# A change to a kernel

A Trainium2 kernel in raw Bass. Each change is traced through the code before it is run; then its result is given, and at the end why.

## The inputs

From the reference program:

~~~python
kernel_name = 'mk_cond_resid_d4_seqx_r2_4bebe5'
~~~

The reference program's inputs, by name, type and shape:

~~~text
x: float32 [32, 128, 2048]
cond_128: float32 [32, 128]
fside_S_0: float32 [128]
L0_cond_W0: float32 [128, 128]
L0_cond_b0: float32 [128]
L0_cond_W1: float32 [128, 128]
L0_cond_b1: float32 [128]
L0_cond_W2: float32 [128, 8]
L0_cond_b2: float32 [8]
L0_cond_weight: float32 [8, 128, 128, 1]
L0_cond_bias_k: float32 [8, 128]
L1_cond_weight: float32 [128, 32, 9]
L1_cond_c_weight: float32 [128, 128]
L2_cond_W0: float32 [128, 128]
L2_cond_b0: float32 [128]
L2_cond_W1: float32 [128, 128]
L2_cond_b1: float32 [128]
L2_cond_W2: float32 [128, 8]
L2_cond_b2: float32 [8]
L2_cond_weight: float32 [8, 128, 128, 1]
L2_cond_bias_k: float32 [8, 128]
L3_cond_W0: float32 [128, 128]
L3_cond_b0: float32 [128]
L3_cond_W1: float32 [128, 128]
L3_cond_b1: float32 [128]
L3_cond_W2: float32 [128, 8]
L3_cond_b2: float32 [8]
L3_cond_weight: float32 [8, 128, 128, 1]
L3_cond_bias_k: float32 [8, 128]
~~~

## The kernel

This version passes the check below. Parts that the changes do not touch are left out, as marked.

~~~python
import itertools
from contextlib import ExitStack
import concourse.bass as bass
from concourse import mybir
F32 = mybir.dt.float32
F32R = mybir.dt.float32r
ALU = mybir.AluOpType
ACT = mybir.ActivationFunctionType
AX_X = mybir.AxisListType.X
P = 128
B = 32
L = 2048
K = 8
PH = 4
G = 4
CG = P // G
T = L // PH
TAPS = 9
SHIFTS = 3
TAPMATS = SHIFTS * PH
NL = 3
OG = 16
NOG = P // OG
HO = OG // 2
HALF_ROWS = P // 2
ROUND = 2
ROUNDS = NOG // ROUND
MIXES = NL * ROUNDS
DMA = 16
PAIR = 2
QUAD = 4
HALVES = 2
PER = PH // HALVES
YBUFS = 4
CONV_A = 18
LAG = 3
LAST_WAIT = 5
# ... lines 38 to 41 left out
N_ONES = N_B2 + K
NB = NL * B
NET_COLS = N_ONES + NB
def half_rows(h):
    return slice(HALF_ROWS * h, HALF_ROWS * (h + 1))
def rows(g):
    return slice(CG * g, CG * (g + 1))
def wait(eng, semaphore, value):
    if value > 0:
        eng.wait_ge(semaphore, value)
def cond_resid_kernel(nc, x, net, consts, mix, bias, conv, c_weight, w3, out):
    with ExitStack() as ctx:
        def sb(name, shape, dt=F32):
            return ctx.enter_context(nc.sbuf_tensor(name, shape, dt))
        def sem(name):
            return ctx.enter_context(nc.semaphore(name))
        def two(name, shape, dt=F32):
            return [sb(f"{name}{j}", shape, dt) for j in range(2)]
        x_sb = two("x_sb", [P, G, T])
        x_hi = two("x_hi", [P, PER, T], F32R)
# ... lines 62 to 71 left out
        a0_rep = sb("a0_rep", [P, 2, G, PAIR, P])
# ... lines 73 to 81 left out
        eye_sb, diagonal_sb = consts_sb[:, 0:P], consts_sb[:, P:P + OG]
        mask_sb = consts_sb[:, P + OG:P + OG + HO]
        fside_sb, eye32_sb = consts_sb[:, P + OG + HO:P + OG + HO + G], consts_sb[:, P + OG + HO + G:]
        a0_dram = nc.dram_tensor("a0_pairs", [B // PAIR, P, PAIR * P], F32).ap()
        m_dram = nc.dram_tensor("m_pairs", [B // PAIR, P, PAIR * P], F32).ap()
        conv_f = sb("conv_f", [P, TAPMATS, P])
        cw_sb = sb("cw_sb", [P, G, P])
        bias_sb = sb("bias_sb", [K, NL, P])
        att3_sb = sb("att3_sb", [P, B])
        hid0 = sb("hid0", [P, NL, B])
        hid1 = sb("hid1", [P, NL, B])
        lmax = sb("lmax", [NB, 1])
        lsub = sb("lsub", [NB, K])
        lexp = sb("lexp", [NB, K])
        lsum = sb("lsum", [NB, 1])
        linv = sb("linv", [NB, 1])
        exps = sb("exps", [NB, 2, K, HO])
        inverses = sb("inverses", [NB, NB])
        att_hi = sb("att_hi", [P, NL, B], F32R)
        att_t = sb("att_t", [K, NL, B])
        c2_att = sb("c2_att", [P, NOG, B])
        def by_og(flat, at):
            return flat[:, at:at + NOG * P].rearrange("p (g m) -> p g m", g=NOG)
        m_flat = m_all[:].rearrange("p n m -> p (n m)")
        mix_f = [by_og(m_flat, NOG * P * n) for n in range(NL)]
        mix_diagonal = [m_flat[:, NOG * P * n:NOG * P * n + NOG * (P + OG)].rearrange(
            "p (g m) -> p g m", g=NOG)[:, :, 0:OG] for n in range(NL)]
        bias2_rows = by_og(a0_rep[:].rearrange("p s g k m -> p (s g k m)"), NOG * P)[0:K]
        rep_flat = m_rep[:].rearrange("p s g k m -> p (s g k m)")
        net_sb = rep_flat[:, 0:NET_COLS]
        w3_sb = by_og(rep_flat, NOG * P)
        x2_flat = [[b[:].rearrange("p g t -> p (g t)") for b in pair] for pair in (x2_hi, x2_lo)]
        mix_parts = [[by_og(x2_flat[half][n // 2], NOG * P * (n % 2)) for half in range(2)] for n in range(NL)]
        def by_batch(flat, at):
            return flat[:, at:at + B * HO].rearrange("p (b o) -> p b o", b=B)
        spread = [[by_batch(b[:].rearrange("p j m -> p (j m)"), 0) for b in (conv_hi, conv_lo)]]
        spread += [[by_batch(x2_flat[half][1], NOG * P + B * HO * n) for half in range(2)] for n in range(NL - 1)]
# ... lines 119 to 125 left out
        def banks(name, n):
            return ctx.enter_context(nc.psum_tensor(name, [P, n, T], F32))
        cv_ps = banks("cv_ps", G)
        aux_ps = banks("aux_ps", G)
        net_loaded = sem("net_loaded")
        net2_loaded = sem("net2_loaded")
        consts_loaded = sem("consts_loaded")
        mix_loaded = [sem(f"mix_loaded{n}") for n in range(NL)]
        bias_loaded = sem("bias_loaded")
        conv_loaded = sem("conv_loaded")
        e_loaded = sem("e_loaded")
        x_loaded = [sem(f"x_loaded{j}") for j in range(2)]
        x_first = [sem(f"x_first{j}") for j in range(2)]
        a0_rep_loaded = [sem(f"a0_rep_loaded{j}") for j in range(2)]
        m_rep_loaded = [sem(f"m_rep_loaded{j}") for j in range(2)]
        stored = [sem(f"stored{j}") for j in range(YBUFS)]
# ... lines 142 to 149 left out
        exp_done = sem("exp_done")
        exps_ready = sem("exps_ready")
        linv_made = sem("linv_made")
        inverses_made = sem("inverses_made")
        att_made = sem("att_made")
        att_split = sem("att_split")
        att3_ready = sem("att3_ready")
        att_t_made = sem("att_t_made")
        att_t_ready = sem("att_t_ready")
        spread_hi = [sem(f"spread_hi{n}") for n in range(NL)]
        spread_lo = [sem(f"spread_lo{n}") for n in range(NL)]
        mix_split = [sem(f"mix_split{n}") for n in range(NL)]
        mix_made = sem("mix_made")
        mix_eyed = [sem(f"mix_eyed{n}") for n in range(NL)]
        mix_out_v = sem("mix_out_v")
        mix_out_a = sem("mix_out_a")
        c_made = sem("c_made")
        bias_out = sem("bias_out")
        c2_att_ready = sem("c2_att_ready")
        e_made = sem("e_made")
# ... lines 170 to 176 left out
        x_hi_done = sem("x_hi_done")
        x_lo_done = sem("x_lo_done")
        l0_done = sem("l0_done")
# ... lines 180 to 188 left out
        RING = len(prep_ps)
        MIX_RING = 3
        def mix_bank(n, half):
            return (*prep_ps, aux_ps[:, 2, :], aux_ps[:, 3, :])[2 * (n % MIX_RING) + half]
        def mix_columns(n, half):
            layer, j = n // ROUNDS, ROUND * OG * (n % ROUNDS)
            to = a0_all if layer == 0 else a23_all[layer - 1]
            return to[:, :, j:j + ROUND * OG].rearrange("p b (g h o) -> p h g b o", g=ROUND, h=2)[:, half]
        h_ps = [[cv_ps[:, h, 0:B]] + [aux_ps[:, 2 * h + n, 0:B] for n in range(NL - 1)] for h in range(2)]
        logits_ps = cv_ps[:, 2, 0:K]
        d_ps = aux_ps[:, 1, 128:128 + G * B].rearrange("p (g n) -> p g n", g=G)
        c2_ps = aux_ps[:, 3, 256:256 + NOG * B].rearrange("p (g n) -> p g n", g=NOG)
        c0_ps = aux_ps[:, 1, 256:256 + B]
        att_ps = aux_ps[:, 0, 0:NB].rearrange("p (n b) -> p n b", b=B)
        att_lo_ps = aux_ps[:, 0, 128:128 + NB].rearrange("p (n b) -> p n b", b=B)
        att_t_ps = aux_ps[0:K, 1, 0:NB].rearrange("k (n b) -> k n b", b=B)
        QUAD_RING = RING - 1
        e_ps = prep_ps[QUAD_RING][:, 0:B]
        block = ctx.enter_context(nc.Block())
        @block.sync
        def _(sp):
            def load_half(n, h):
                sp.dma_start(x_sb[n % 2][:, PER * h:PER * (h + 1)],
                             x[n, :, PER * h:PER * (h + 1), :]).then_inc(x_first[h], DMA)
            def load(n):
                wait(sp, x_lo_done, HALVES * (n - 1))
                sp.dma_start(x_sb[n % 2][:], x[n]).then_inc(x_loaded[n % 2], DMA)
            def save(src, scratch, first, last, saved):
                sp.dma_start(scratch[first:last].rearrange("q p x -> p q x"),
                             src[:, PAIR * first:PAIR * last, :].rearrange("p (q n) m -> p q (n m)",
                                                                           n=PAIR)).then_inc(saved, DMA)
            def replicate(scratch, dst, loaded, pair, phases):
                for p in phases:
                    sp.dma_start(dst[rows(p), pair % 2].rearrange("c g n m -> c g (n m)"),
                                 scratch[pair].rearrange("(g c) x -> c g x", g=G)).then_inc(loaded[pair % 2], DMA)
            def replicate_a0(pair, phases):
                if pair < B // PAIR:
                    sp.wait_ge(a0_saved[min(pair, 1)], DMA)
                    wait(sp, a0_split, 2 * PAIR * (pair - 1))
                    replicate(a0_dram, a0_rep, a0_rep_loaded, pair, phases)
            def replicate_m(pair, phases):
                if pair < B // PAIR:
                    sp.wait_ge(m_saved[min(PAIR * pair // QUAD, 1)], DMA)
                    wait(sp, m_split, 2 * PAIR * (pair - 1))
                    replicate(m_dram, m_rep, m_rep_loaded, pair, phases)
            def store_last(p):
                k = HALVES * (B - 1) + p // PER
                if p % 2 == 0:
                    sp.wait_ge(y_out, PH * (B - 1) + p // 2 + 1)
                else:
                    sp.wait_ge(last_out, p // 2 + 1)
                sp.dma_start(out[B - 1, :, p, :], y_all[:, k % YBUFS, p % PER]).then_inc(stored[k % YBUFS], DMA)
            def store(n, h):
                k = HALVES * n + h
                sp.wait_ge(y_out, PH * n + PER * (h + 1))
                sp.dma_start(out[n, :, PER * h:PER * (h + 1), :], y_all[:, k % YBUFS]).then_inc(stored[k % YBUFS], DMA)
            sp.dma_start(net_sb[:, :N_W1], net[:, :N_W1]).then_inc(net_loaded, DMA)
            sp.dma_start(net_sb[:, N_W1:], net[:, N_W1:]).then_inc(net2_loaded, DMA)
            sp.dma_start(mix_f[0], mix[:, 0]).then_inc(mix_loaded[0], DMA)
            sp.dma_start(consts_sb[:], consts).then_inc(consts_loaded, DMA)
            for n in range(1, NL):
                sp.dma_start(mix_f[n], mix[:, n]).then_inc(mix_loaded[n], DMA)
            sp.dma_start(cw_sb[:], c_weight).then_inc(bias_loaded, DMA)
            sp.dma_start(bias_sb[:], bias[:, :NL * P].rearrange("k (n m) -> k n m", n=NL)).then_inc(bias_loaded, DMA)
            load_half(0, 0)
            load_half(0, 1)
            sp.dma_start(conv_f[:], conv).then_inc(conv_loaded, DMA)
            sp.dma_start(bias2_rows, bias[:, NL * P:].rearrange("k (g m) -> k g m", g=NOG)).then_inc(e_loaded, DMA)
            sp.dma_start(w3_sb, w3).then_inc(e_loaded, DMA)
            load(1)
            sp.wait_ge(mix_out_v, ROUNDS)
            sp.wait_ge(mix_out_a, ROUNDS)
            save(a0_all, a0_dram, 0, 1, a0_saved[0])
            replicate_a0(0, range(PH))
            save(a0_all, a0_dram, 1, B // PAIR, a0_saved[1])
            load(2)
            sp.wait_ge(c_made, 1)
            replicate_a0(1, range(PH))
            sp.wait_ge(m_out, 1)
            save(m_all, m_dram, 0, QUAD // PAIR, m_saved[0])
            sp.wait_ge(e_made, 1)
            sp.wait_ge(bias_out, 2)
            replicate_m(0, range(PH))
            load(3)
            sp.wait_ge(m_out, B // QUAD)
            save(m_all, m_dram, QUAD // PAIR, B // PAIR, m_saved[1])
            for n in range(B):
# ... lines 276 to 289 left out
        def _(pe):
            def hidden(layer, n):
                pe.wait_ge(net2_loaded if layer else net_loaded, DMA)
                if layer:
                    pe.wait_ge(gelus[0], n + 1)
                w, a = (w1_sb[:, n, :], hid0[:, n, :]) if layer else (w0_sb[:, n, :], cond_sb)
                pe.matmul(h_ps[layer][n], w, a, start=True, stop=True).then_inc(h_made[layer], 1)
            def logits():
                pe.matmul(logits_ps[0:NB], ones_sb, b2_sb, start=True, stop=False, skip_group_check=True)
                for n in range(NL):
                    pe.wait_ge(gelus[1], n + 1)
                    mm = pe.matmul(logits_ps[rows(n)], hid1[:, n, :], w2_sb[:, n, :], start=False, stop=True,
                                   skip_group_check=True)
                mm.then_inc(logits_made, 1)
            def attention():
                pe.wait_ge(exps_ready, 1)
                pe.wait_ge(inverses_made, 1)
                pe.matmul(att_ps.rearrange("p n b -> p (n b)"), exps[:].rearrange("q h k o -> q (h k o)"),
                          inverses[:], start=True, stop=True).then_inc(att_made, 1)
                pe.matmul(att_t_ps.rearrange("k n b -> k (n b)"), lexp[:], inverses[:], start=True,
                          stop=True).then_inc(att_t_made, 1)
            def warm(n):
                for _ in range(n):
                    pe.matmul(prep_ps[RING - 1][:, 0:P], w0_sb[:, 0, :], w0_sb[:, 1, :], start=True, stop=True)
            def bias_d():
                pe.wait_ge(bias_loaded, 2 * DMA)
                pe.wait_ge(att_t_ready, 1)
                for g in range(G):
                    pe.matmul(d_ps[:, g, :], cw_sb[:, g, :], cond_sb, start=True, stop=True)
            def mixture(n):
                layer, j = n // ROUNDS, n % ROUNDS
                wait(pe, mix_out_v, n + 1 - MIX_RING)
                wait(pe, mix_out_a, n + 1 - MIX_RING)
                (w_hi, w_lo), (a_hi, a_lo) = mix_parts[layer], spread[layer]
                for k, (w, a) in enumerate(((w_hi, a_hi), (w_lo, a_hi), (w_hi, a_lo))):
                    if j == 0:
                        pe.wait_ge(mix_split[layer], min(k, 1) + 1)
                        pe.wait_ge((spread_hi, spread_lo)[k // 2][layer], 1)
                    for i in range(ROUND):
                        for h in range(2):
                            mm = pe.matmul(mix_bank(n, h)[:, B * HO * i:B * HO * (i + 1)],
                                           w[half_rows(h), ROUND * j + i, :],
                                           a[half_rows(h)].rearrange("p b o -> p (b o)"), start=(k == 0 and i == 0),
                                           stop=(k == 2), skip_group_check=True)
                mm.then_inc(mix_made, 1)
            def quad_product(m):
                if m == 0:
                    pe.wait_ge(mix_out_v, MIXES)
                    pe.wait_ge(mix_out_a, MIXES)
                wait(pe, m_out, m + 1 - QUAD_RING)
                for k in range(QUAD):
                    n = QUAD * m + k
                    mm = pe.matmul(prep_ps[m % QUAD_RING][:, P * k:P * (k + 1)], a23_all[0][:, n, :],
                                   a23_all[1][:, n, :], start=True, stop=True)
                mm.then_inc(m_made, 1)
            def bias_0():
                pe.matmul(c0_ps, bias_sb[:, 0, :], att_t[:, 0, :], start=True, stop=True)
            def bias_2(groups):
                pe.wait_ge(e_loaded, 2 * DMA)
                for g in groups:
                    mm = pe.matmul(c2_ps[:, g, :], bias2_rows[:, g, :], att_t[:, 1, :], start=True, stop=True)
                return mm
            def bias_e(groups):
                if 0 in groups:
                    pe.wait_ge(c2_att_ready, 1)
                    for n in range(1, NL):
                        pe.matmul(e_ps, bias_sb[:, n, :], att_t[:, n, :], start=(n == 1), stop=False)
                for g in groups:
                    mm = pe.matmul(e_ps, w3_sb[:, g, :], c2_att[:, g, :], start=False, stop=(g == NOG - 1))
                return mm
            def layer0_steps(n, p):
                if n == 0 and p == 0:
                    pe.wait_ge(spread_lo[NL - 1], 1)
                    pe.wait_ge(att_t_ready, 1)
                    pe.wait_ge(c2_att_ready, 1)
                    pe.wait_ge(bias_out, 2)
                pe.wait_ge(a0_split, 2 * (n + 1))
                wait(pe, y_out, PH * (n - 3) + p + 1)
                i, steps = 0, 3 * G
                for g in range(G):
                    h = g // PER
                    if g % PER == 0:
                        pe.wait_ge(x_lo_done, HALVES * n + h + 1)
                    for w, a in ((a0_hi, x_hi), (a0_lo, x_hi), (a0_hi, x_lo)):
                        mm = pe.matmul(aux_ps[:, p, :], w[n % 2][rows(p), g, :], a[h][rows(p), g % PER, :],
                                       start=(i == 0), stop=(i == steps - 1))
                        i += 1
                        if i == steps:
                            mm.then_inc(l0_done, 1)
                        yield
# ... lines 380 to 397 left out
            def out_bank(n, p):
                return (cv_ps if n == B - 1 else aux_ps)[:, p, :]
# ... lines 400 to 415 left out
            def lane(g):
                for _ in range(LAG * g):
                    yield
                for n in range(B - 1):
                    yield from layer0_steps(n + 1, g)
                    conv = conv_steps(n, g)
                    if 0 < n < B - 2:
                        yield from itertools.islice(conv, CONV_A)
                        yield from out_steps(n - 1, g)
                    yield from conv
                yield from out_steps(B - 3, g)
                yield from conv_steps(B - 1, g)
                yield from out_steps(B - 2, g)
                for _ in range(LAST_WAIT - LAG * g):
                    yield
                yield from out_steps(B - 1, g)
            def in_turn(quads):
                while sum([next(q, True) is None for q in quads]):
                    pass
            for n in range(NL):
                hidden(0, n)
            for n in range(NL):
                hidden(1, n)
            logits()
            warm(4)
            attention()
            for n in range(MIXES):
                mixture(n)
            bias_d()
            bias_0()
            quad_product(0)
            bias_2(range(0, 4))
            quad_product(1)
            bias_2(range(4, NOG)).then_inc(c_made, 1)
            quad_product(2)
            quad_product(3)
            in_turn([layer0_steps(0, p) for p in range(PH)])
            quad_product(4)
            bias_e(range(0, 4))
            quad_product(5)
            bias_e(range(4, NOG)).then_inc(e_made, 1)
            quad_product(6)
            quad_product(7)
            in_turn([lane(g) for g in range(G)])
        @block.scalar
        def _(act):
            def gelu(layer, n):
                bias, to = ((b0_sb, hid0), (b1_sb, hid1))[layer]
                act.wait_ge(h_made[layer], n + 1)
                nc.scalar.activation(to[:, n, :], h_ps[layer][n], ACT.Gelu, bias=bias[:, n:n + 1]).then_inc(gelus[layer], 1)
            def mix_evacuate(n):
                act.wait_ge(mix_made, n + 1)
                nc.scalar.activation(mix_columns(n, 1),
                                     mix_bank(n, 1).rearrange("p (g b o) -> p g b o", g=ROUND, b=B),
                                     ACT.Identity).then_inc(mix_out_a, 1)
            for layer in range(2):
                for n in range(NL):
                    gelu(layer, n)
            act.wait_ge(logits_less_max, 1)
            nc.scalar.activation(lexp[:], lsub[:], ACT.Exp).then_inc(exp_done, 1)
            act.wait_ge(exp_done, 1)
            nc.scalar.activation(exps[:], lexp[:].unsqueeze(1).unsqueeze(3).to_broadcast([NB, 2, K, HO]),
                                 ACT.Identity).then_inc(exps_ready, 1)
            act.wait_ge(consts_loaded, DMA)
            act.wait_ge(linv_made, 1)
            nc.scalar.activation(inverses[:], eye_sb[0:NB, 0:NB], ACT.Identity,
                                 scale=linv[:]).then_inc(inverses_made, 1)
            def split_x_hi(h):
                act.wait_ge(x_first[h], DMA)
                nc.scalar.activation(x_hi[h][:], x_sb[0][:, PER * h:PER * (h + 1)], ACT.Identity).then_inc(x_hi_done, 1)
            def split_mix_hi(n):
                act.wait_ge(mix_eyed[n], 1)
                nc.scalar.activation(mix_parts[n][0], mix_f[n], ACT.Identity).then_inc(mix_split[n], 1)
            def x1_out(n):
                for p in range(PH):
                    act.wait_ge(l0_done, PH * n + p + 1)
                    nc.scalar.activation(x1_hi[n % 2][:, p, 1:T + 1], aux_ps[:, p, :], ACT.Identity,
                                         bias=c0_all[:, n:n + 1]).then_inc(x1_hi_done, 1)
            def x2_out(n):
                for g in range(G):
                    act.wait_ge(conv_done, PH * n + g + 1)
                    nc.scalar.activation(x2_hi[n % 2][:, g, :], cv_ps[:, g, :], ACT.Identity,
                                         bias=d_all[:, n, g:g + 1]).then_inc(x2_hi_done, 1)
            def evacuate_y(n, phases=range(PH)):
                for p in phases:
                    k = HALVES * n + p // PER
                    if p % PER == 0:
                        wait(act, stored[k % YBUFS], DMA * (k // YBUFS))
                    act.wait_ge(y_done, PH * n + p + 1)
                    bank = cv_ps if n == B - 1 else aux_ps
                    nc.scalar.activation(y_all[:, k % YBUFS, p % PER, :], bank[:, p, :], ACT.Identity,
                                         bias=e_all[:, n:n + 1]).then_inc(y_out, 1)
            def m_evacuate(m):
                act.wait_ge(m_made, m + 1)
                nc.scalar.activation(m_all[:, QUAD * m:QUAD * (m + 1), :].rearrange("p n m -> p (n m)"),
                                     prep_ps[m % QUAD_RING], ACT.Identity).then_inc(m_out, 1)
            split_mix_hi(1)
            split_mix_hi(2)
            for n in range(MIXES):
                mix_evacuate(n)
            split_x_hi(0)
            split_x_hi(1)
            for m in range(4):
                m_evacuate(m)
            act.wait_ge(bias_out, 2)
            x1_out(0)
            for m in range(4, B // QUAD):
                m_evacuate(m)
            for n in range(B):
                if 0 < n:
                    x2_out(n - 1)
                if n + 1 < B:
                    x1_out(n + 1)
                if n == 1:
                    act.wait_ge(e_out, 1)
                if 0 < n < B - 2:
                    evacuate_y(n - 1)
            evacuate_y(B - 3)
            x2_out(B - 1)
            evacuate_y(B - 2)
            evacuate_y(B - 1, range(0, PH, 2))
        @block.gpsimd
        def _(pool):
            for j in range(2):
                for buf in (x1_hi[j], x1_lo[j]):
                    nc.gpsimd.memset(buf[:, :, 0:T + 2:T + 1].bitcast(F32), 0.0).then_inc(zero_cols, 1)
            def add_identity(n):
                pool.wait_ge(mix_loaded[n], DMA)
                nc.gpsimd.tensor_tensor(mix_diagonal[n], mix_diagonal[n],
                                        diagonal_sb.unsqueeze(1).to_broadcast([P, NOG, OG]),
                                        ALU.add).then_inc(mix_eyed[n], 1)
            def split_mix_lo(n):
                pool.wait_ge(mix_eyed[n], 1)
                pool.wait_ge(mix_split[n], 1)
                nc.gpsimd.tensor_tensor(mix_parts[n][1], mix_f[n], mix_parts[n][0].bitcast(F32),
                                        ALU.subtract).then_inc(mix_split[n], 1)
            def split_a0(n):
                pair = n // PAIR
                src = a0_rep[:, pair % 2, :, n % PAIR, :]
                pool.wait_ge(a0_rep_loaded[pair % 2], DMA * PH * (pair // 2 + 1))
                wait(pool, l0_done, PH * (n - 1))
                nc.gpsimd.tensor_copy(a0_hi[n % 2][:], src).then_inc(a0_split, 1)
                pool.wait_ge(a0_split, 2 * n + 1)
                nc.gpsimd.tensor_tensor(a0_lo[n % 2][:], src, a0_hi[n % 2][:].bitcast(F32),
                                        ALU.subtract).then_inc(a0_split, 1)
            def split_m(n):
                pair = n // PAIR
                src = m_rep[:, pair % 2, :, n % PAIR, :]
                pool.wait_ge(m_rep_loaded[pair % 2], DMA * PH * (pair // 2 + 1))
                wait(pool, y_done, PH * (n - 1))
                nc.gpsimd.tensor_copy(m_hi[n % 2][:], src).then_inc(m_split, 1)
                pool.wait_ge(m_split, 2 * n + 1)
                nc.gpsimd.tensor_tensor(m_lo[n % 2][:], src, m_hi[n % 2][:].bitcast(F32),
                                        ALU.subtract).then_inc(m_split, 1)
            pool.wait_ge(consts_loaded, DMA)
            add_identity(0)
            add_identity(1)
            split_mix_lo(0)
            add_identity(2)
            split_mix_lo(1)
            split_mix_lo(2)
            pool.wait_ge(conv_loaded, DMA)
            for q in range(PH):
                centre = conv_f[:, PH + q, rows(q)]
                nc.gpsimd.tensor_tensor(centre, centre, eye32_sb, ALU.add).then_inc(pool_chain, 1)
            pool.wait_ge(pool_chain, PH)
            pool.wait_ge(mix_made, ROUNDS)
            nc.gpsimd.tensor_copy(conv_hi[:], conv_f[:]).then_inc(conv_split, 1)
            pool.wait_ge(conv_split, 1)
            nc.gpsimd.tensor_tensor(conv_lo[:], conv_f[:], conv_hi[:].bitcast(F32), ALU.subtract).then_inc(conv_split, 1)
            split_a0(0)
            split_a0(1)
            for n in range(B):
                if n + 2 < B:
                    split_a0(n + 2)
                split_m(n)
        @block.vector
        def _(dve):
            steps = [0]
            def after(ins):
                steps[0] += 1
                ins.then_inc(chain, 1)
                dve.wait_ge(chain, steps[0])
            def mix_evacuate(n):
                dve.wait_ge(mix_made, n + 1)
                nc.vector.tensor_copy(mix_columns(n, 0),
                                      mix_bank(n, 0).rearrange("p (g b o) -> p g b o", g=ROUND,
                                                               b=B)).then_inc(mix_out_v, 1)
            def split_x_lo(n, h):
                dve.wait_ge(x_hi_done, HALVES * n + h + 1)
                nc.vector.tensor_tensor(x_lo[h][:], x_sb[n % 2][:, PER * h:PER * (h + 1)], x_hi[h][:].bitcast(F32),
                                        ALU.subtract).then_inc(x_lo_done, 1)
            def split_x(n, h):
                dve.wait_ge(x_loaded[n % 2], DMA * ((n + 1) // 2 if n % 2 else n // 2))
                wait(dve, l0_done, PH * n)
                nc.vector.tensor_copy(x_hi[h][:], x_sb[n % 2][:, PER * h:PER * (h + 1)]).then_inc(x_hi_done, 1)
                split_x_lo(n, h)
            def x1_out(n):
                for p in range(PH):
                    dve.wait_ge(x1_hi_done, PH * n + p + 1)
                    nc.vector.scalar_tensor_tensor(x1_lo[n % 2][:, p, 1:T + 1], aux_ps[:, p, :], c0_all[:, n:n + 1],
                                                   x1_hi[n % 2][:, p, 1:T + 1].bitcast(F32), ALU.add,
                                                   ALU.subtract).then_inc(x1_lo_done, 1)
            def x2_out(n):
                for g in range(G):
                    dve.wait_ge(x2_hi_done, PH * n + g + 1)
                    nc.vector.scalar_tensor_tensor(x2_lo[n % 2][:, g, :], cv_ps[:, g, :], d_all[:, n, g:g + 1],
                                                   x2_hi[n % 2][:, g, :].bitcast(F32), ALU.add,
                                                   ALU.subtract).then_inc(x2_lo_done, 1)
            def spread_part(layer, half):
                src = (att_ps, att_lo_ps)[half][:, layer, :]
                nc.vector.tensor_tensor(spread[layer][half], src.unsqueeze(2).to_broadcast([P, B, HO]),
                                        mask_sb.unsqueeze(1).to_broadcast([P, B, HO]),
                                        ALU.mult).then_inc((spread_hi, spread_lo)[half][layer], 1)
            dve.wait_ge(mix_eyed[0], 1)
            nc.vector.tensor_copy(mix_parts[0][0], mix_f[0]).then_inc(mix_split[0], 1)
            dve.wait_ge(logits_made, 1)
            after(nc.vector.tensor_reduce(lmax[:], logits_ps[0:NB], AX_X, ALU.max))
            nc.vector.tensor_tensor(lsub[:], logits_ps[0:NB], lmax[:].to_broadcast([NB, K]),
                                    ALU.subtract).then_inc(logits_less_max, 1)
            dve.wait_ge(exp_done, 1)
            after(nc.vector.tensor_reduce(lsum[:], lexp[:], AX_X, ALU.add))
            nc.vector.reciprocal(linv[:], lsum[:]).then_inc(linv_made, 1)
            dve.wait_ge(consts_loaded, DMA)
            dve.wait_ge(att_made, 1)
            spread_part(0, 0)
            nc.vector.tensor_copy(att_hi[:], att_ps).then_inc(att_split, 1)
            dve.wait_ge(att_split, 1)
            nc.vector.tensor_tensor(att_lo_ps, att_ps, att_hi[:].bitcast(F32), ALU.subtract).then_inc(att_split, 1)
            dve.wait_ge(att_split, 2)
            spread_part(0, 1)
            spread_part(1, 0)
            spread_part(1, 1)
            nc.vector.tensor_copy(att3_sb[:], att_ps[:, 2, :]).then_inc(att3_ready, 1)
            dve.wait_ge(att_t_made, 1)
            nc.vector.tensor_copy(att_t[:], att_t_ps).then_inc(att_t_ready, 1)
            mix_evacuate(0)
            spread_part(2, 0)
            mix_evacuate(1)
            spread_part(2, 1)
            for n in range(2, MIXES):
                mix_evacuate(n)
            split_x_lo(0, 0)
            split_x_lo(0, 1)
            dve.wait_ge(c_made, 1)
            nc.vector.tensor_copy(c0_all[:], c0_ps).then_inc(bias_out, 1)
            nc.vector.tensor_tensor(d_all[:].rearrange("p n g -> p g n"), d_ps,
                                    fside_sb.unsqueeze(2).to_broadcast([P, G, B]), ALU.add).then_inc(bias_out, 1)
            dve.wait_ge(att3_ready, 1)
            nc.vector.tensor_tensor(c2_att[:], c2_ps, att3_sb[:].unsqueeze(1).to_broadcast([P, NOG, B]),
                                    ALU.mult).then_inc(c2_att_ready, 1)
            dve.wait_ge(bias_out, 2)
            x1_out(0)
            split_x(1, 0)
            split_x(1, 1)
            dve.wait_ge(e_made, 1)
            nc.vector.tensor_copy(e_all[:], e_ps).then_inc(e_out, 1)
            for n in range(B + 1):
                if 0 < n:
                    x2_out(n - 1)
                if n + 1 < B:
# ... lines 677 to 680 left out
            for p in range(1, PH, 2):
                k = HALVES * (B - 1) + p // PER
                dve.wait_ge(stored[k % YBUFS], DMA * (k // YBUFS))
                dve.wait_ge(y_done, PH * (B - 1) + p + 1)
                nc.vector.tensor_scalar(y_all[:, k % YBUFS, p % PER, :], cv_ps[:, p, :], e_all[:, B - 1:B], None,
                                        ALU.add).then_inc(last_out, 1)
_INS = ["x", "net", "consts", "mix", "bias", "conv", "c_weight", "w3"]
def kernel(**inputs):
# ... lines 689 to 693 left out
    def stack(name, axis):
        return np.stack([a[f"{n}_cond_{name}"] for n in layers], axis=axis)
# ... lines 696 to 703 left out
    def by_phase(m):
        m = m.reshape(m.shape[0], G, 1, CG)
        return np.broadcast_to(m, (m.shape[0], G, PH, CG)).reshape(m.shape[0], G, P)
    def by_columns(m):
        return m.reshape(K, NOG, 2, HO, P).transpose(2, 0, 3, 1, 4).reshape(P, NOG, P)
    w = [a[f"{n}_cond_weight"][..., 0] for n in layers]
    laid = {
# ... lines 711 to 715 left out
                                               np.zeros((P - NL, K + NB), np.float32)])], axis=1),
        "consts": np.concatenate([np.eye(P, dtype=np.float32), np.eye(OG, dtype=np.float32).reshape(2, 1, HO, OG).repeat(K, 1).reshape(P, OG),
                                  np.tile(np.eye(HO, dtype=np.float32), (2 * K, 1)),
                                  by_phase(a["fside_S_0"].reshape(1, P))[0].T,
                                  np.tile(np.eye(CG, dtype=np.float32), (G, 1))], axis=1),
        "mix": np.stack([by_columns(w[0]), by_columns(w[1].transpose(0, 2, 1)), by_columns(w[2])], axis=1),
        "bias": np.concatenate([stack("bias_k", 1).reshape(K, NL * P), np.broadcast_to(
            a["L2_cond_bias_k"].reshape(K, NOG, 2, 1, HO), (K, NOG, 2, K, HO)).reshape(K, NOG * P)], axis=1),
        "w3": by_columns(w[2].transpose(0, 2, 1)),
        "conv": conv.reshape(P, TAPMATS, P),
        "c_weight": by_phase(a["L1_cond_c_weight"].T),
    }
    nc = bacc.Bacc("TRN2", target_bir_lowering=False, num_devices=1)
    arrays, args = {}, []
    for name in _INS:
        v = np.ascontiguousarray(laid[name])
        arrays[f"in_{name}_dram"] = v
        args.append(nc.dram_tensor(f"in_{name}_dram", v.shape, mybir.dt.from_np(v.dtype), kind="ExternalInput").ap())
    args.append(nc.dram_tensor("out_dram", (B, P, PH, T), F32, kind="ExternalOutput").ap())
# ... lines 735 to 738 left out
~~~

## The check

Each version is built for the chip and then run in the instruction-level simulator with its race detector on. The run must end, and the outputs must be finite and agree with the reference within bounds. A version can fail by a data race, a semaphore race, a deadlock, NaN or inf, wrong values, a read of memory that it has not written, or a refusal by the build. The simulator fills memory that was never written with NaN and refuses most reads of bytes that still belong to an earlier tile.

## Change 1, to the kernel above

~~~diff
--- before.py
+++ after.py
@@ -87,7 +87,8 @@
         conv_f = sb("conv_f", [P, TAPMATS, P])
         cw_sb = sb("cw_sb", [P, G, P])
         bias_sb = sb("bias_sb", [K, NL, P])
-        att3_sb = sb("att3_sb", [P, B])
+        att3_diag = sb("att3_diag", [K, K, B])
+        ones_k = sb("ones_k", [K, P])
         hid0 = sb("hid0", [P, NL, B])
         hid1 = sb("hid1", [P, NL, B])
         lmax = sb("lmax", [NB, 1])
@@ -99,17 +100,17 @@
         inverses = sb("inverses", [NB, NB])
         att_hi = sb("att_hi", [P, NL, B], F32R)
         att_t = sb("att_t", [K, NL, B])
-        c2_att = sb("c2_att", [P, NOG, B])
+        c2_sb = sb("c2_sb", [P, B])
+        c2_att = sb("c2_att", [P, K, B])
         def by_og(flat, at):
             return flat[:, at:at + NOG * P].rearrange("p (g m) -> p g m", g=NOG)
         m_flat = m_all[:].rearrange("p n m -> p (n m)")
         mix_f = [by_og(m_flat, NOG * P * n) for n in range(NL)]
         mix_diagonal = [m_flat[:, NOG * P * n:NOG * P * n + NOG * (P + OG)].rearrange(
             "p (g m) -> p g m", g=NOG)[:, :, 0:OG] for n in range(NL)]
-        bias2_rows = by_og(a0_rep[:].rearrange("p s g k m -> p (s g k m)"), NOG * P)[0:K]
         rep_flat = m_rep[:].rearrange("p s g k m -> p (s g k m)")
         net_sb = rep_flat[:, 0:NET_COLS]
-        w3_sb = by_og(rep_flat, NOG * P)
+        w3_sb = rep_flat[:, K * P:2 * K * P].rearrange("p (k m) -> p k m", k=K)
         x2_flat = [[b[:].rearrange("p g t -> p (g t)") for b in pair] for pair in (x2_hi, x2_lo)]
         mix_parts = [[by_og(x2_flat[half][n // 2], NOG * P * (n % 2)) for half in range(2)] for n in range(NL)]
         def by_batch(flat, at):
@@ -153,7 +154,8 @@
         inverses_made = sem("inverses_made")
         att_made = sem("att_made")
         att_split = sem("att_split")
-        att3_ready = sem("att3_ready")
+        ones_set = sem("ones_set")
+        att3_diag_ready = sem("att3_diag_ready")
         att_t_made = sem("att_t_made")
         att_t_ready = sem("att_t_ready")
         spread_hi = [sem(f"spread_hi{n}") for n in range(NL)]
@@ -197,7 +199,8 @@
         h_ps = [[cv_ps[:, h, 0:B]] + [aux_ps[:, 2 * h + n, 0:B] for n in range(NL - 1)] for h in range(2)]
         logits_ps = cv_ps[:, 2, 0:K]
         d_ps = aux_ps[:, 1, 128:128 + G * B].rearrange("p (g n) -> p g n", g=G)
-        c2_ps = aux_ps[:, 3, 256:256 + NOG * B].rearrange("p (g n) -> p g n", g=NOG)
+        c2_ps = aux_ps[:, 1, 256 + B:256 + 2 * B]
+        att3_ps = aux_ps[:, 0, 256:256 + K * B].rearrange("p (k n) -> p k n", k=K)
         c0_ps = aux_ps[:, 1, 256:256 + B]
         att_ps = aux_ps[:, 0, 0:NB].rearrange("p (n b) -> p n b", b=B)
         att_lo_ps = aux_ps[:, 0, 128:128 + NB].rearrange("p (n b) -> p n b", b=B)
@@ -246,15 +249,14 @@
             sp.dma_start(net_sb[:, N_W1:], net[:, N_W1:]).then_inc(net2_loaded, DMA)
             sp.dma_start(mix_f[0], mix[:, 0]).then_inc(mix_loaded[0], DMA)
             sp.dma_start(consts_sb[:], consts).then_inc(consts_loaded, DMA)
+            sp.dma_start(cw_sb[:], c_weight).then_inc(bias_loaded, DMA)
             for n in range(1, NL):
                 sp.dma_start(mix_f[n], mix[:, n]).then_inc(mix_loaded[n], DMA)
-            sp.dma_start(cw_sb[:], c_weight).then_inc(bias_loaded, DMA)
-            sp.dma_start(bias_sb[:], bias[:, :NL * P].rearrange("k (n m) -> k n m", n=NL)).then_inc(bias_loaded, DMA)
+            sp.dma_start(bias_sb[:], bias.rearrange("k (n m) -> k n m", n=NL)).then_inc(bias_loaded, DMA)
             load_half(0, 0)
             load_half(0, 1)
             sp.dma_start(conv_f[:], conv).then_inc(conv_loaded, DMA)
-            sp.dma_start(bias2_rows, bias[:, NL * P:].rearrange("k (g m) -> k g m", g=NOG)).then_inc(e_loaded, DMA)
-            sp.dma_start(w3_sb, w3).then_inc(e_loaded, DMA)
+            sp.dma_start(w3_sb, w3.rearrange("p (k m) -> p k m", k=K)).then_inc(e_loaded, DMA)
             load(1)
             sp.wait_ge(mix_out_v, ROUNDS)
             sp.wait_ge(mix_out_a, ROUNDS)
@@ -262,7 +264,6 @@
             replicate_a0(0, range(PH))
             save(a0_all, a0_dram, 1, B // PAIR, a0_saved[1])
             load(2)
-            sp.wait_ge(c_made, 1)
             replicate_a0(1, range(PH))
             sp.wait_ge(m_out, 1)
             save(m_all, m_dram, 0, QUAD // PAIR, m_saved[0])
@@ -312,8 +313,7 @@
                 for _ in range(n):
                     pe.matmul(prep_ps[RING - 1][:, 0:P], w0_sb[:, 0, :], w0_sb[:, 1, :], start=True, stop=True)
             def bias_d():
-                pe.wait_ge(bias_loaded, 2 * DMA)
-                pe.wait_ge(att_t_ready, 1)
+                pe.wait_ge(bias_loaded, DMA)
                 for g in range(G):
                     pe.matmul(d_ps[:, g, :], cw_sb[:, g, :], cond_sb, start=True, stop=True)
             def mixture(n):
@@ -342,20 +342,22 @@
                     mm = pe.matmul(prep_ps[m % QUAD_RING][:, P * k:P * (k + 1)], a23_all[0][:, n, :],
                                    a23_all[1][:, n, :], start=True, stop=True)
                 mm.then_inc(m_made, 1)
-            def bias_0():
+            def biases():
+                pe.wait_ge(bias_loaded, 2 * DMA)
+                pe.wait_ge(ones_set, 1)
+                pe.wait_ge(att3_diag_ready, 1)
                 pe.matmul(c0_ps, bias_sb[:, 0, :], att_t[:, 0, :], start=True, stop=True)
-            def bias_2(groups):
-                pe.wait_ge(e_loaded, 2 * DMA)
-                for g in groups:
-                    mm = pe.matmul(c2_ps[:, g, :], bias2_rows[:, g, :], att_t[:, 1, :], start=True, stop=True)
-                return mm
-            def bias_e(groups):
-                if 0 in groups:
+                pe.matmul(att3_ps.rearrange("p k n -> p (k n)"), ones_k[:], att3_diag[:].rearrange("j k n -> j (k n)"),
+                          start=True, stop=True)
+                pe.matmul(c2_ps, bias_sb[:, 1, :], att_t[:, 1, :], start=True, stop=True).then_inc(c_made, 1)
+            def bias_e(options):
+                if 0 in options:
+                    pe.wait_ge(e_loaded, DMA)
                     pe.wait_ge(c2_att_ready, 1)
                     for n in range(1, NL):
                         pe.matmul(e_ps, bias_sb[:, n, :], att_t[:, n, :], start=(n == 1), stop=False)
-                for g in groups:
-                    mm = pe.matmul(e_ps, w3_sb[:, g, :], c2_att[:, g, :], start=False, stop=(g == NOG - 1))
+                for k in options:
+                    mm = pe.matmul(e_ps, w3_sb[:, k, :], c2_att[:, k, :], start=False, stop=(k == K - 1))
                 return mm
             def layer0_steps(n, p):
                 if n == 0 and p == 0:
@@ -437,23 +439,19 @@
             for n in range(NL):
                 hidden(1, n)
             logits()
-            warm(4)
+            warm(2)
+            bias_d()
+            warm(1)
             attention()
             for n in range(MIXES):
                 mixture(n)
-            bias_d()
-            bias_0()
-            quad_product(0)
-            bias_2(range(0, 4))
-            quad_product(1)
-            bias_2(range(4, NOG)).then_inc(c_made, 1)
-            quad_product(2)
-            quad_product(3)
+            biases()
+            for m in range(5):
+                quad_product(m)
+            bias_e(range(0, 4))
             in_turn([layer0_steps(0, p) for p in range(PH)])
-            quad_product(4)
-            bias_e(range(0, 4))
             quad_product(5)
-            bias_e(range(4, NOG)).then_inc(e_made, 1)
+            bias_e(range(4, K)).then_inc(e_made, 1)
             quad_product(6)
             quad_product(7)
             in_turn([lane(g) for g in range(G)])
@@ -480,9 +478,11 @@
             act.wait_ge(linv_made, 1)
             nc.scalar.activation(inverses[:], eye_sb[0:NB, 0:NB], ACT.Identity,
                                  scale=linv[:]).then_inc(inverses_made, 1)
-            def split_x_hi(h):
-                act.wait_ge(x_first[h], DMA)
-                nc.scalar.activation(x_hi[h][:], x_sb[0][:, PER * h:PER * (h + 1)], ACT.Identity).then_inc(x_hi_done, 1)
+            def split_x_hi(n, h):
+                act.wait_ge((x_loaded[1] if n else x_first[h]), DMA)
+                wait(act, l0_done, PH * n)
+                wait(act, x_hi_done, (HALVES * n + h) * n)
+                nc.scalar.activation(x_hi[h][:], x_sb[n][:, PER * h:PER * (h + 1)], ACT.Identity).then_inc(x_hi_done, 1)
             def split_mix_hi(n):
                 act.wait_ge(mix_eyed[n], 1)
                 nc.scalar.activation(mix_parts[n][0], mix_f[n], ACT.Identity).then_inc(mix_split[n], 1)
@@ -513,13 +513,14 @@
             split_mix_hi(2)
             for n in range(MIXES):
                 mix_evacuate(n)
-            split_x_hi(0)
-            split_x_hi(1)
-            for m in range(4):
+            split_x_hi(0, 0)
+            split_x_hi(0, 1)
+            for m in range(5):
                 m_evacuate(m)
             act.wait_ge(bias_out, 2)
             x1_out(0)
-            for m in range(4, B // QUAD):
+            split_x_hi(1, 1)
+            for m in range(5, B // QUAD):
                 m_evacuate(m)
             for n in range(B):
                 if 0 < n:
@@ -536,6 +537,7 @@
             evacuate_y(B - 1, range(0, PH, 2))
         @block.gpsimd
         def _(pool):
+            nc.gpsimd.memset(ones_k[:], 1.0).then_inc(ones_set, 1)
             for j in range(2):
                 for buf in (x1_hi[j], x1_lo[j]):
                     nc.gpsimd.memset(buf[:, :, 0:T + 2:T + 1].bitcast(F32), 0.0).then_inc(zero_cols, 1)
@@ -569,8 +571,8 @@
                                         ALU.subtract).then_inc(m_split, 1)
             pool.wait_ge(consts_loaded, DMA)
             add_identity(0)
+            split_mix_lo(0)
             add_identity(1)
-            split_mix_lo(0)
             add_identity(2)
             split_mix_lo(1)
             split_mix_lo(2)
@@ -610,8 +612,8 @@
                 wait(dve, l0_done, PH * n)
                 nc.vector.tensor_copy(x_hi[h][:], x_sb[n % 2][:, PER * h:PER * (h + 1)]).then_inc(x_hi_done, 1)
                 split_x_lo(n, h)
-            def x1_out(n):
-                for p in range(PH):
+            def x1_out(n, phases=range(PH)):
+                for p in phases:
                     dve.wait_ge(x1_hi_done, PH * n + p + 1)
                     nc.vector.scalar_tensor_tensor(x1_lo[n % 2][:, p, 1:T + 1], aux_ps[:, p, :], c0_all[:, n:n + 1],
                                                    x1_hi[n % 2][:, p, 1:T + 1].bitcast(F32), ALU.add,
@@ -627,12 +629,12 @@
                 nc.vector.tensor_tensor(spread[layer][half], src.unsqueeze(2).to_broadcast([P, B, HO]),
                                         mask_sb.unsqueeze(1).to_broadcast([P, B, HO]),
                                         ALU.mult).then_inc((spread_hi, spread_lo)[half][layer], 1)
-            dve.wait_ge(mix_eyed[0], 1)
-            nc.vector.tensor_copy(mix_parts[0][0], mix_f[0]).then_inc(mix_split[0], 1)
             dve.wait_ge(logits_made, 1)
             after(nc.vector.tensor_reduce(lmax[:], logits_ps[0:NB], AX_X, ALU.max))
             nc.vector.tensor_tensor(lsub[:], logits_ps[0:NB], lmax[:].to_broadcast([NB, K]),
                                     ALU.subtract).then_inc(logits_less_max, 1)
+            dve.wait_ge(mix_eyed[0], 1)
+            nc.vector.tensor_copy(mix_parts[0][0], mix_f[0]).then_inc(mix_split[0], 1)
             dve.wait_ge(exp_done, 1)
             after(nc.vector.tensor_reduce(lsum[:], lexp[:], AX_X, ALU.add))
             nc.vector.reciprocal(linv[:], lsum[:]).then_inc(linv_made, 1)
@@ -646,9 +648,11 @@
             spread_part(0, 1)
             spread_part(1, 0)
             spread_part(1, 1)
-            nc.vector.tensor_copy(att3_sb[:], att_ps[:, 2, :]).then_inc(att3_ready, 1)
             dve.wait_ge(att_t_made, 1)
             nc.vector.tensor_copy(att_t[:], att_t_ps).then_inc(att_t_ready, 1)
+            nc.vector.tensor_tensor(att3_diag[:], att_t_ps[:, 2, :].unsqueeze(1).to_broadcast([K, K, B]),
+                                    eye_sb[0:K, 0:K].unsqueeze(2).to_broadcast([K, K, B]),
+                                    ALU.mult).then_inc(att3_diag_ready, 1)
             mix_evacuate(0)
             spread_part(2, 0)
             mix_evacuate(1)
@@ -661,13 +665,14 @@
             nc.vector.tensor_copy(c0_all[:], c0_ps).then_inc(bias_out, 1)
             nc.vector.tensor_tensor(d_all[:].rearrange("p n g -> p g n"), d_ps,
                                     fside_sb.unsqueeze(2).to_broadcast([P, G, B]), ALU.add).then_inc(bias_out, 1)
-            dve.wait_ge(att3_ready, 1)
-            nc.vector.tensor_tensor(c2_att[:], c2_ps, att3_sb[:].unsqueeze(1).to_broadcast([P, NOG, B]),
+            after(nc.vector.tensor_copy(c2_sb[:], c2_ps))
+            nc.vector.tensor_tensor(c2_att[:], att3_ps, c2_sb[:].unsqueeze(1).to_broadcast([P, K, B]),
                                     ALU.mult).then_inc(c2_att_ready, 1)
+            split_x(1, 0)
             dve.wait_ge(bias_out, 2)
-            x1_out(0)
-            split_x(1, 0)
-            split_x(1, 1)
+            x1_out(0, range(0, PER))
+            split_x_lo(1, 1)
+            x1_out(0, range(PER, PH))
             dve.wait_ge(e_made, 1)
             nc.vector.tensor_copy(e_all[:], e_ps).then_inc(e_out, 1)
             for n in range(B + 1):
@@ -719,9 +724,8 @@
                                   by_phase(a["fside_S_0"].reshape(1, P))[0].T,
                                   np.tile(np.eye(CG, dtype=np.float32), (G, 1))], axis=1),
         "mix": np.stack([by_columns(w[0]), by_columns(w[1].transpose(0, 2, 1)), by_columns(w[2])], axis=1),
-        "bias": np.concatenate([stack("bias_k", 1).reshape(K, NL * P), np.broadcast_to(
-            a["L2_cond_bias_k"].reshape(K, NOG, 2, 1, HO), (K, NOG, 2, K, HO)).reshape(K, NOG * P)], axis=1),
-        "w3": by_columns(w[2].transpose(0, 2, 1)),
+        "bias": stack("bias_k", 1).reshape(K, NL * P),
+        "w3": w[2].transpose(2, 0, 1).reshape(P, K * P),
         "conv": conv.reshape(P, TAPMATS, P),
         "c_weight": by_phase(a["L1_cond_c_weight"].T),
     }
~~~

### Trace

Step 1. Hunks in order.
- Buffers: `att3_sb` goes; `att3_diag` [8,8,32], `ones_k` [8,128], `c2_sb` [128,32] arrive; `c2_att` keeps 8x32 columns.
- `bias2_rows` goes; `w3_sb` is still columns 1024..2047 of `m_rep`.
- Semaphores: `att3_ready` goes; `ones_set` and `att3_diag_ready` arrive.
- PSUM: `c2_ps` moves to aux bank 1, columns 288..319; `att3_ps` takes aux bank 0, columns 256..511.
- SP: `cw_sb` loads earlier, there is one bias DMA, `e_loaded` gets 16, and `c_made` is not awaited before `replicate_a0(1)`.
- PE: `bias_d` runs before `attention`; `biases` replaces `bias_0` and `bias_2`; quads 0..4 and `bias_e(0..3)` precede layer 0.
- ACT: `split_x_hi(n, h)`; `split_x_hi(1, 1)` follows `x1_out(0)`; m 0..4 are evacuated before it.
- Pool: `ones_k` memset; `split_mix_lo(0)` moves up.
- DVE: `mix_parts[0][0]` copy moves down; `att3_diag` product; c2 in two instructions; `split_x(1, 0)` moves before `x1_out(0)`, which is cut in two around `split_x_lo(1, 1)`.
- Host: `bias` and `w3` are laid out anew.

Step 2. Values. Does the new bias algebra agree? `att3_diag[j,k,b]` = att3[j,b] where j = k. The ones matmul over j gives att3[k,b] on all 128 partitions, and `c2_att[m,k,b]` = c2[m,b]*att3[k,b]. `w3` holds w[2] transposed (2,0,1): partition = last axis, then k, then the output. The old `by_columns` of transpose(0,2,1) also put the last axis in its contraction rows. The sum over k and m is the same.

Step 3. Operands. `att3_diag` reads one PSUM tensor and one SBUF tensor; `c2_att` reads `att3_ps` and `c2_sb`. The Trainium skill's PSUM page allows a VectorE instruction one PSUM tensor input, and both comply. `after(...)` waits for `c2_sb` before it is read. `ones_set` covers `ones_k`; it is not touched by DMA.

Step 4. PSUM before layer 0. `bias_d` writes bank 1, where `h_ps[0][2]` lay; ACT read it before `gelus[0]` reached 3, which `hidden(1, 2)` awaited. The new `attention` group with start=True clears bits of bank 1, not the finished `d_ps` data. `biases` writes bank 0: the last DVE reader is `spread_part(2,1)`, and `mixture(8)` waits for `spread_lo[2]`. Bank 1's last DVE reader raises `att3_diag_ready`, which is awaited. `e_ps` stays open in `prep_ps[3]` while quad 5 uses ring index 2 and layer 0 uses aux banks. Those are separate.

Step 5. Removed waits. `c_made` guarded `bias2_rows` in slot 1 of `a0_rep`; that reader is gone. `m_rep` slots are still guarded by `e_made` and `bias_out`. `bias_loaded` at 16 in `bias_d`: two DMAs share it, but the second DMA may post some increments before the first is full. `bias_d` reads `cw_sb` at `bias_loaded >= 16` while the `bias_sb` DMA, issued later without a wait, adds to the same semaphore. The DMA page of the Trainium skill warns of exactly this: two DMAs in flight sharing a semaphore can meet the wait before the first has landed. Before the change the only wait was for 32, the total. So this is a possible early read of `cw_sb`, and a wait different increments can meet. Whether it comes to be depends on timing: two big `mix_f` DMAs sit between them.

Step 6. `x_hi_done`. ACT makes 1 and 2; DVE's `split_x(1,0)` makes 3 after `split_x_lo(0,1)` saw 2. ACT's (1,1) waits for (2*1+1)*1 = 3, then makes 4. DVE waits for 4 before `split_x_lo(1,1)`. `x_loaded[1]` at 16 is read by both; `load(3)` waits for `x_lo_done` 4, so no mixing. Each threshold has one source.

Step 7. Deadlock. DVE `split_x(1,0)` waits for `l0_done` 4. PE needs `c2_att_ready` and `bias_out` 2, both raised before it, `m_out` 2 for quad 4, and `x_lo_done` 2. ACT runs m 0..4, then x1. DVE waits for `x_hi_done` 4 after x1 phases 0 and 1; ACT reaches it after its own four x1 instructions. No cycle appears.

Step 8. Reuse of aux banks by item 1. What protects the n = 0 results in `aux_ps[:, p, :]` from `layer0_steps(1, p)`? Its waits are `a0_split` >= 4, `y_out` with 4*(-2)+p+1 <= 0 (none), and `x_lo_done` >= 2+h+1, hence 3 before the first matmul. It never names `x1_lo_done` or `x1_hi_done`. Before the change DVE ran all of `x1_out(0)` and then `split_x(1,0)`, so `x_lo_done` 3 implied that the four bank reads were issued and completed ahead of it, and each waited for ACT's read.

Step 9. Now DVE issues `split_x(1, 0)` (raises `x_lo_done` to 3), then `x1_out(0)` for p 0 and 1, then `split_x_lo(1,1)` (4), then p 2 and 3. Lane 0's first matmul writes aux bank 0 with start=True after seeing 3. DVE's read of bank 0 by `x1_out(0, range(0, PER))` comes after the increment to 3. Lane 1 starts 3 turns later with the same threshold against bank 1. Lane 2 starts at turn 6, when lane 0 has reached g = 2 and awaited 4; bank 2's DVE read is after 4. Bank 3 likewise.

Step 10. Does another wait supply the order? Quads 5, 6, 7 wait for `m_out` 3, 4, 5. ACT formerly made m_out 5 after `x1_out(0)`; now m = 4 is evacuated before it, so that order is gone too, and ACT's own bank reads are loose. `a0_split` 4 comes from `split_a0(1)`, whose `l0_done` wait is 0. `bias_e(4..7)` has no wait. The first touch of bank 0 in the lanes is layer 0, ahead of `conv_steps` (partly left out), so no hidden wait precedes it on PE.

Step 11. Forecast. The unordered PE write against the ACT and DVE reads of aux banks 0..3 lacks any edge on every schedule. It also invites the bank collision that the PSUM page describes. The shared `bias_loaded` threshold of step 5 is met earlier in the program, but it turns on whether the separated DMAs overlap, so it ranks second as a semaphore race. A data race on `aux_ps` is the expected failure.

Verdict before the run: it fails with a data race (chance of passing: 7 in 100).

### Result

The version failed with a semaphore race.

~~~text
SemaphoreRace: PE (I-543) waits for semaphore $106 bias_loaded >= 16, which can be met by SP (I-56) (incremented it to 16) and also by SP (I-59) (incremented it to 32): on hardware the wait may pass after either.
~~~

## Trying a fix

Step 5 found this: `bias_d`'s wait (I-543) counts either the `cw_sb` load (I-56, to 16) or the `bias_sb` load (I-59, to 32). Each load needs its own semaphore. Steps 8 to 10 also stand, so `layer0_steps` regains its order after the aux-bank reads through `x1_lo_done`.

~~~diff
--- before.py
+++ after.py
@@ -134,4 +134,5 @@
         mix_loaded = [sem(f"mix_loaded{n}") for n in range(NL)]
         bias_loaded = sem("bias_loaded")
+        cw_loaded = sem("cw_loaded")
         conv_loaded = sem("conv_loaded")
         e_loaded = sem("e_loaded")
@@ -250,5 +251,5 @@
             sp.dma_start(mix_f[0], mix[:, 0]).then_inc(mix_loaded[0], DMA)
             sp.dma_start(consts_sb[:], consts).then_inc(consts_loaded, DMA)
-            sp.dma_start(cw_sb[:], c_weight).then_inc(bias_loaded, DMA)
+            sp.dma_start(cw_sb[:], c_weight).then_inc(cw_loaded, DMA)
             for n in range(1, NL):
                 sp.dma_start(mix_f[n], mix[:, n]).then_inc(mix_loaded[n], DMA)
@@ -314,5 +315,5 @@
                     pe.matmul(prep_ps[RING - 1][:, 0:P], w0_sb[:, 0, :], w0_sb[:, 1, :], start=True, stop=True)
             def bias_d():
-                pe.wait_ge(bias_loaded, DMA)
+                pe.wait_ge(cw_loaded, DMA)
                 for g in range(G):
                     pe.matmul(d_ps[:, g, :], cw_sb[:, g, :], cond_sb, start=True, stop=True)
@@ -344,5 +345,5 @@
                 mm.then_inc(m_made, 1)
             def biases():
-                pe.wait_ge(bias_loaded, 2 * DMA)
+                pe.wait_ge(bias_loaded, DMA)
                 pe.wait_ge(ones_set, 1)
                 pe.wait_ge(att3_diag_ready, 1)
@@ -367,4 +368,5 @@
                     pe.wait_ge(bias_out, 2)
                 pe.wait_ge(a0_split, 2 * (n + 1))
+                wait(pe, x1_lo_done, PH * (n - 1) + p + 1)
                 wait(pe, y_out, PH * (n - 3) + p + 1)
                 i, steps = 0, 3 * G
~~~

Each load then has one semaphore whose full count is 16, so neither wait can be met by the other load. The added wait is empty at n = 0; at n = 1 it needs `x1_out(0)` on ACT and DVE, which waits for nothing in the lanes, so no cycle appears. One more semaphore fits. The remaining risk is a guard in left-out lines, such as the one for `e_ps`, that the new DVE order weakened. Chance of passing: 86 in 100.

The patched version passed the check.

The pass confirms the patch as a whole; it was not run on a chip. Separate semaphores cure the reported fault and keep `bias_d` early. "Each load needs its own semaphore" goes too far: `bias_d` could have waited for `2 * DMA`. No run tested the `x1_lo_done` wait alone, so it is unproven. By the printed order it cures the `aux_ps` fault.

## Why change 1 failed

The rule is in the message: a wait must not be one that either increment can meet. Before the change the wait for `2 * DMA`, which only both loads reach, protected `bias_d`. By the DMA page, the `bias_sb` load, with 8 partitions, uses k = 8 engines and the sequencer writes the other 8 at once. Eight completions of `cw_sb` would then suffice, so a chip could multiply stale weights (not run).

The trace in hindsight. Step 5 found the exact pair, but its close, "Whether it comes to be depends on timing", holds only for the early read on a chip, not for the ambiguity of the wait. Step 11 carried this on by saying it "turns on whether the separated DMAs overlap". The two `mix_f` loads between them order nothing, since SP only issues them, and no `sp.wait_ge` stands there. The ambiguity is thus in the program on every schedule, and `bias_d` comes on PE long before the lanes.

The `aux_ps` fault was a sound reading, though no message shows it: `split_x(1, 0)` raises `x_lo_done` to 3 before `x1_out(0, range(0, PER))`. The patched version adds the missing order in `layer0_steps`.

Step 11 overstated its reach with "ACT and DVE reads of aux banks 0..3". Lane 2 starts on turn 7, after lane 0 has awaited 4, and ACT's `split_x_hi(1, 1)` behind that count follows all of ACT's `x1_out(0)`. So ACT's reads are loose only on banks 0 and 1, while DVE's are loose on all four.

To carry over. When a wait on a semaphore shared by several DMAs is lowered below their total, check that each load the wait does not count is ordered after the wait, or after the increments that the wait counts. If neither holds, the wait is ambiguous whatever other transfers lie between the loads.
